# Two-key attention, gated expert mixture, linear layer and LSTM over chunks

A Trainium2 kernel in raw Bass, and a series of changes to it. Each change is traced through the code, then its result is given.

The sequence is cut into four chunks of 256 time steps; for each chunk the tensor engine makes attention, shared and routed expert units, a linear layer and the LSTM gate inputs `xz`, which go to a DRAM scratch and come back in small pieces through `staged`, all but each chunk's first eight steps, which are copied there from `xz_sb`. The LSTM runs one time step at a time: `pe` puts gate sums in banks 0 to 2, DVE transposes them into banks 3 and 4, ACT applies the sigmoids and tanhs, and DVE updates `cell_b` and `h_ring`. While one chunk's LSTM runs, `job` computes the next chunk's expert, linear and first gate-input products in `bank[7]`, one tile per time step. Five engine programs run in parallel and are ordered only by counting semaphores such as `xz_out`, `t_if`, `hid` and `cell`, several of which `pool` or a memset starts at 1. After every eight steps `pool` adds `h_ring` to `stream`, which `sp` later stores to `y`.

## The inputs

The reference program's inputs, by name, type and shape:

~~~text
x: float32 [2, 1024, 256]
cond_1024: float32 [2, 256]
L0_cond_W_q: float32 [256, 256]
L0_cond_b_q: float32 [256]
L0_cond_W_kv: float32 [256, 512]
L0_cond_b_kv: float32 [512]
L0_cond_no_op_k: float32 [1, 16, 1, 16]
L0_cond_no_op_v: float32 [1, 16, 1, 16]
L0_cond_W_proj: float32 [256, 256]
L0_cond_b_proj: float32 [256]
L1_cond_router_w: float32 [8, 256]
L1_cond_router_t_w: float32 [8, 256]
L1_cond_router_bias: float32 [8]
L1_cond_sw1: float32 [512, 256]
L1_cond_sw3: float32 [512, 256]
L1_cond_sw2: float32 [256, 512]
L1_cond_rw1: float32 [8, 128, 256]
L1_cond_rw2: float32 [8, 256, 128]
L2_cond_weight_matrix: float32 [512, 256]
L2_cond_W_proj: float32 [256, 256]
L2_cond_b_proj: float32 [256]
L3_cond_Wx: float32 [256, 1024]
L3_cond_Wh: float32 [256, 1024]
L3_cond_b: float32 [1024]
~~~

## The kernel

This version passes the check below. Parts that the changes do not touch are left out, as marked.

~~~python
from contextlib import ExitStack
import concourse.bass as bass
from concourse import mybir
F32 = mybir.dt.float32
ALU = mybir.AluOpType
ACT = mybir.ActivationFunctionType
AX = mybir.AxisListType
P = 128
B, T, D = 2, 1024, 256
C = D // P
HEADS = 16
HS = 512
MS = HS // P
E = 8
G4 = 4 * D
TOP_K = 2
EPS = 1e-9
CT = 256
CHUNKS = T // CT
NT = B * CT
Q = NT // P
HALVES = CT // P
XZ_COLS = 512
NXZ = Q * (G4 // XZ_COLS)
U_COLS = 64
Q_ORDER = tuple(range(0, Q, HALVES)) + tuple(q for q in range(Q) if q % HALVES)
XZ_BANKS = (7, 0, 1, 2, 3, 4)
LIN_BANKS = (4, 7)
U = 8
ITERS = T // U
HU = U // 2
J = 4
HC = D // J
GI, GF, GO, GC = 0, 1, 2, 3
CITERS = CT // U
STORES = 2
UPS = E + 2 * MS
UNITS = MS + E
OUTS = UNITS // 2
JOBS = UPS + C * OUTS
DOWN = 2 * UPS
SIDE_XZ = 2
assert HU == Q and C == 2 and JOBS + C + SIDE_XZ == CITERS
SMALL = {}
def _pack_small():
    at = 0
    for name, width in (("cond", C * B), ("b_q", C), ("b_kv", 2 * C), ("no_k", C), ("no_v", C),
                        ("b_proj", C), ("b_proj2", C), ("router", C * E), ("router_t", C * E),
                        ("router_bias", E), ("head", C * HEADS), ("before", E * E), ("ident", 16)):
        SMALL[name] = (at, at + width)
        at += width
    return at
N_SMALL = _pack_small()
def cond_stack_kernel(nc, x, small, wkv, wq, wproj, moe, wu, we, wproj2, wx, wh, bias_z, y):
    ctx = ExitStack()
    with ctx:
        def sb(name, shape):
            return ctx.enter_context(nc.sbuf_tensor(name, shape, F32))
        def sem(name):
            return ctx.enter_context(nc.semaphore(name))
        xz_dram = nc.dram_tensor("xz_scratch", (B, T, G4), F32).ap()
        comb_dram = nc.dram_tensor("comb_scratch", (CHUNKS, NT * E), F32).ap()
# ... lines 63 to 73 left out
        def part(name, pattern=None, **kw):
            ap = small_sb[:, SMALL[name][0]:SMALL[name][1]]
            return ap.rearrange(pattern, **kw) if pattern else ap
# ... lines 77 to 126 left out
        hidden = sb("hidden", [P, UNITS, NT])
        xz_sb = sb("xz_sb", [P, Q, G4])
        staged = sb("staged", [P, 2, 4, D])
        blocks = sb("blocks", [P, 2, P])
# ... lines 131 to 133 left out
        bank = [ctx.enter_context(nc.psum_tensor(f"bank{n}", [P, 512], F32)) for n in range(8)]
        t_if_b = bank[3][:, 0:3 * HC].rearrange("p (g c r) -> p g c r", g=3, r=32)
        t_c_b = bank[4][:, 0:HC].rearrange("p (c r) -> p c r", r=32)
        cell_b = bank[5][:, 0:4 * C * B].rearrange("p (v q k) -> p v q k", v=2, k=2)
        g_pairs = bank[6][:, 0:4 * C * B].rearrange("p (v q k) -> p v q k", v=2, k=2)
        c_tanh = bank[6][:, 4 * C * B:6 * C * B].rearrange("p (v q) -> p v q", v=2)
        small_in = sem("small_in")
        x_in = [sem(f"x_in{i}") for i in range(CHUNKS)]
        w_in = {n: sem(f"{n}_in") for n in ("wkv", "wq", "wproj", "up", "down", "wu", "we", "wproj2",
                                            "wx", "wh", "bias_z")}
        kv_made = sem("kv_made")
        kv_out = sem("kv_out")
        diff_made = sem("diff_made")
        heads_made = sem("heads_made")
        u_made = sem("u_made")
        u_out = sem("u_out")
        rep_made = sem("rep_made")
        score_made = sem("score_made")
        score_out = sem("score_out")
        value_made = sem("value_made")
        value_out = sem("value_out")
        term_made = sem("term_made")
# ... lines 156 to 209 left out
        side_gelu = sem("side_gelu")
        y_stored = sem("y_stored")
        block = ctx.enter_context(nc.Block())
        @block.sync
        def _(sp):
            sp.dma_start(small_sb[:, :], small).then_inc(small_in, 16)
            for name, dst, src in (("wkv", wkv_sb, wkv), ("wq", wq_sb, wq), ("wproj", wproj_sb, wproj),
                                   ("up", moe_sb[:, 0:DOWN, :], moe[:, 0:DOWN, :]),
                                   ("down", moe_sb[:, DOWN:, :], moe[:, DOWN:, :]), ("we", we_sb, we),
                                   ("wx", wx_sb, wx), ("bias_z", bias_z_sb, bias_z), ("wh", wh_sb, wh)):
                sp.dma_start(dst[:], src).then_inc(w_in[name], 16)
            def keep_gates(m):
                sp.wait_ge(comb_out, m + 1)
                sp.dma_start(comb_dram[m:m + 1, :].rearrange("a (q p e) -> p (a q) e", q=Q, e=E),
                             comb[:, :, :]).then_inc(comb_stored, 16)
            def spread(m):
                sp.dma_start(comb_all[:, :, :].rearrange("p n e -> p (n e)"),
                             comb_dram[bass.ds(m, 1), :].partition_broadcast(P).rearrange("p a n -> p (a n)")
                             ).then_inc(comb_in, 16)
            def gate_inputs(m):
                rows = [sp.snap(m * CT + half * P) for half in range(HALVES)]
                tiles = [sp.snap(m * NXZ + 2 * (at + 1)) for at in range(Q)]
                for at, q in enumerate(Q_ORDER):
                    b, half = q // HALVES, q % HALVES
                    sp.wait_ge(xz_out, tiles[at])
                    if half == 0:
                        for n in range(2):
                            sp.dma_start(staged[b * HU:(b + 1) * HU, n, :, :].rearrange("p g d -> p (g d)"),
                                         xz_sb[n * HU:(n + 1) * HU, q, :]).then_inc(staged_in[n], 16)
                    sp.dma_start(xz_dram[b, bass.ds(rows[half], P), :],
                                 xz_sb[:, q, :]).then_inc(xz_stored[q], 16)
            def gate_inputs_stored(m):
                stored = sp.snap(m * 16 + 32)
                for q in range(Q):
                    sp.wait_ge(xz_stored[q], stored)
            def stage(used, n, at):
                sp.wait_ge(staged_used[n], used)
                for b in range(B):
                    sp.dma_start(staged[b * HU:(b + 1) * HU, n, :, :].rearrange("p g d -> p (g d)"),
                                 xz_dram[b, bass.ds(at, HU), :]).then_inc(staged_in[n], 16)
            def bring(used, n, block_):
                sp.wait_ge(block_used[n], used)
                sp.dma_start(blocks[:, n, :], moe_sb[:, bass.ds(block_, 1), :].rearrange("p a n -> p (a n)")
                             ).then_inc(block_in[n], 16)
            def rounds(i, first, length, job=None):
                with sp.Fori(0, length) as k:
                    at = [sp.snap(i * CT + k * U + (first * U + U + n * HU)) for n in range(2)]
                    used = sp.snap(i * CITERS + k + (first + 1))
                    if job is not None:
                        jobs = sp.snap(i * JOBS + k + (job + 1))
                        block_ = [sp.snap(k * 2 + (2 * job + n)) for n in range(2)]
                    for n in range(2):
                        stage(used, n, at[n])
                        if job is not None:
                            bring(jobs, n, block_[n])
            per_store = CITERS // STORES
            def store(i, piece):
                at, count = sp.snap(i * CT + piece * per_store * U), sp.snap(
                    i * CITERS + ((piece + 1) * per_store + 1))
                sp.wait_ge(added, count)
                sp.dma_start(y[:, :, :, bass.ds(at, per_store * U)],
                             stream[:, :, :, bass.ds(at, per_store * U)]).then_inc(y_stored, 16)
            keep_gates(0)
            sp.wait_ge(comb_stored, 32)
            spread(0)
            for m in range(1, CHUNKS):
                keep_gates(m)
            sp.wait_ge(w_in["up"], 16)
            for n in range(2):
                bring(1, n, n)
            sp.wait_ge(staged_clear, 1)
            gate_inputs(0)
            with sp.Fori(0, CHUNKS - 1) as i:
                chunk_, scaled = sp.snap(i + 1), sp.snap(i * E + E)
                gate_inputs_stored(i)
                sp.wait_ge(w_in["down"], 16)
                sp.wait_ge(comb_stored, 16 * (CHUNKS + 1))
                sp.wait_ge(expert_out, scaled)
                spread(chunk_)
# ... lines 289 to 300 left out
                gate_inputs(i + 1)
            gate_inputs_stored(CHUNKS - 1)
            for piece in range(STORES):
                rounds(CHUNKS - 1, piece * per_store, per_store - piece)
                store(CHUNKS - 1, piece)
            sp.wait_ge(y_stored, 16 * STORES * CHUNKS)
        @block.gpsimd
        def _(pool):
            pool.sem_inc(x3_kept, 1)
            for q in range(Q):
                pool.sem_inc(xz_stored[q], 16)
            pool.sem_inc(added, 1)
            pool.sem_inc(comb_stored, 16)
            pool.sem_inc(x1_kept, 1)
            for n in range(2):
                pool.sem_inc(block_used[n], 1)
            pool.sem_inc(expert_taken, 1)
            pool.sem_inc(unit_taken, 1)
            pool.memset(staged[:, :, :, :], 0.0).then_inc(staged_clear, 1)
            with pool.Fori(0, CHUNKS) as i:
                pool.wait_ge(x1_out, i * C + C)
                pool.tensor_copy(stream[:, :, :, bass.ds(i * CT, CT)],
                                 x1[:, :, :].rearrange("p c (b t) -> p c b t", b=B)).then_inc(x1_kept, 1)
            def keep(m):
                pool.wait_ge(x3_out, m * (C * B) + C * B)
                pool.tensor_copy(stream[:, :, :, bass.ds(m * CT, CT)],
                                 x3[:, :, :].rearrange("p c (b t) -> p c b t", b=B)).then_inc(x3_kept, 1)
            def add(m, it):
                pool.wait_ge(x3_kept, m + 2)
                pool.wait_ge(hid, it * U + U + 1)
                out = stream[:, :, :, bass.ds(it * U, U)].rearrange("p c b t -> p (c b) t")
                pool.tensor_tensor(out, out, h_ring[:, :, :, :].rearrange("p u c b -> p (c b) u"),
                                   ALU.add).then_inc(added, 1)
            keep(0)
            with pool.Fori(0, CHUNKS - 1) as i:
                with pool.Fori(0, CITERS) as k:
                    add(i, i * CITERS + k)
                keep(i + 1)
            with pool.Fori(0, CITERS) as k:
                add(CHUNKS - 1, k + (CHUNKS - 1) * CITERS)
        @block.scalar
        def _(act):
            for i in range(CHUNKS):
                times = slice(i * CT, (i + 1) * CT)
                act.dma_start(stream[:, :, :, times], x[:, :, :, times]).then_inc(x_in[i], 16)
                if i == 0:
                    act.dma_start(wproj2_sb[:], wproj2).then_inc(w_in["wproj2"], 16)
                    act.dma_start(wu_sb[:], wu).then_inc(w_in["wu"], 16)
            act.preload_act_table_set("sigmoid_and_others")
            act.wait_ge(small_in, 16)
            def weigh(i):
                act.wait_ge(d_made, i + 1)
                if i > 0:
                    act.wait_ge(attn_made, i * C)
                for b in range(B):
                    nc.scalar.activation(w1[:, b, :], bank[0][0:HEADS, b * CT:(b + 1) * CT], ACT.Sigmoid,
                                         bias=score_b[:, b:b + 1]).then_inc(w1_out, 1)
            def gate(i):
                act.wait_ge(s_in_out, i + 1)
                if i > 0:
                    act.wait_ge(comb_out, i)
                nc.scalar.activation(s_all[:, :, :].rearrange("p q e -> p (q e)"),
                                     s_in[:, :, :].rearrange("p q e -> p (q e)"), ACT.Sigmoid).then_inc(s_out, 1)
            def shared_gate(m):
                act.wait_ge(up_made, m + 1)
                if m >= 2:
                    act.wait_ge(gated_out, m - 1)
                nc.scalar.activation(sig[:, m % 2, :], bank[4 + 2 * (m % 2)][:, :],
                                     ACT.Sigmoid).then_inc(sig_out, 1)
# ... lines 370 to 388 left out
            gate(3)
            def steps(it, side=None):
                begun = [act.snap(it * U + u + 2) for u in range(U)]
                for u in range(U):
                    if side and u in side:
                        side[u]()
                    par, now = u % 2, begun[u]
                    act.wait_ge(t_if, now)
                    nc.scalar.activation(if_act[:, par, :, :, 0], t_if_b[:, 0:2, :, 0:B],
                                         ACT.Sigmoid).then_inc(a_if, 1)
                    act.wait_ge(t_c, now)
                    nc.scalar.activation(g_pairs[:, par, :, 1], t_c_b[:, :, 0:B], ACT.Tanh).then_inc(a_c, 1)
                    act.wait_ge(t_o, now)
                    nc.scalar.activation(o_act[:, par, :], t_if_b[:, 2, :, 0:B], ACT.Sigmoid).then_inc(a_o, 1)
                    act.wait_ge(cell, now)
                    nc.scalar.activation(c_tanh[:, par, :], cell_b[:, par, :, 1],
                                         ACT.Tanh).then_inc(cell_tanh, 1)
# ... lines 406 to 408 left out
                    def take_expert():
                        act.wait_ge(block_used[1], i * JOBS + e + 2)
                        nc.scalar.activation(hidden[:, bass.ds(e + MS, 1), :].rearrange("p a n -> p (a n)"),
                                             bank[7][:, :], ACT.Copy).then_inc(expert_taken, 1)
# ... lines 413 to 418 left out
                    def take_gate():
                        act.wait_ge(block_used[1], i * JOBS + m * 2 + (E + 2))
                        nc.scalar.activation(gate_in[:, :], bank[7][:, :], ACT.Copy).then_inc(gate_taken, 1)
                    def side_sigmoid():
                        act.wait_ge(gate_taken, i * MS + m + 1)
                        nc.scalar.activation(sig[:, 0, :], gate_in[:, :], ACT.Sigmoid).then_inc(side_sig, 1)
# ... lines 425 to 431 left out
        def _(dve):
            def pairs(ap):
                return ap.unsqueeze(2).to_broadcast([P, C, B])
# ... lines 435 to 445 left out
            for dst, src in ((k_heads, k_diff), (v_heads, v_diff)):
                for m in range(C):
                    nc.vector.tensor_tensor(dst[:, m, :, :],
                                            head[:, m, :].unsqueeze(1).to_broadcast([P, B, HEADS]),
                                            src[:, m, :].unsqueeze(2).to_broadcast([P, B, HEADS]),
                                            ALU.mult).then_inc(heads_made, 1)
            dve.wait_ge(score_made, 1)
            nc.vector.tensor_copy(score_w[:, :, :, :].rearrange("p c b h -> p (c b h)"),
                                  bank[1][:, 0:C * B * HEADS]).then_inc(score_out, 1)
            nc.vector.tensor_copy(score_b[:, :], bank[2][0:HEADS, 0:B]).then_inc(score_out, 1)
            dve.wait_ge(value_made, 1)
            nc.vector.tensor_copy(value_w[:, :, :].rearrange("h b d -> h (b d)"),
                                  bank[3][0:HEADS, :]).then_inc(value_out, 1)
            dve.wait_ge(value_made, 2)
            nc.vector.tensor_tensor(attn_b[:, :], bank[4][:, 0:C], b_proj, ALU.add).then_inc(value_out, 1)
            dve.wait_ge(value_out, 2)
            def attended(i):
                dve.wait_ge(x1_kept, i + 1)
                if i > 0:
                    dve.wait_ge(route_made, i)
                dve.wait_ge(x_in[i], 16)
                for c in range(C):
                    dve.wait_ge(attn_made, i * C + c + 1)
                    nc.vector.scalar_tensor_tensor(
                        out=x1[:, c, :].rearrange("p (b t) -> p b t", b=B),
                        in0=bank[1 + c][:, :].rearrange("p (b t) -> p b t", b=B), scalar=attn_b[:, c:c + 1],
                        in1=stream[:, c, :, i * CT:(i + 1) * CT], op0=ALU.add, op1=ALU.add).then_inc(x1_out, 1)
            def route(i):
                if i == 0:
# ... lines 475 to 477 left out
                    dve.wait_ge(term_out, 1)
                else:
                    dve.wait_ge(s_out, i)
                dve.wait_ge(route_made, i + 1)
# ... lines 482 to 488 left out
                def step(ins):
                    done[0] += 1
                    ins.then_inc(top_step, 1)
                    dve.wait_ge(top_step, i * steps + done[0])
# ... lines 493 to 520 left out
            def shared_units(m):
                pair = 4 + 2 * (m % 2)
                dve.wait_ge(sig_out, m + 1)
                nc.vector.tensor_tensor(gated[:, m % 2, :], sig[:, m % 2, :], bank[pair][:, :],
                                        ALU.mult).then_inc(gated_out, 1)
                dve.wait_ge(gated_out, m + 1)
                nc.vector.tensor_tensor(hidden[:, m, :], gated[:, m % 2, :], bank[pair + 1][:, :],
                                        ALU.mult).then_inc(shared_out, 1)
            def scale(e):
                nc.vector.tensor_tensor(hidden[:, MS + e, :], hidden[:, MS + e, :], comb_all[:, :, e],
                                        ALU.mult).then_inc(expert_out, 1)
            def layer2(m, c, src):
                nc.vector.scalar_tensor_tensor(out=x2[:, c, :].rearrange("p (b t) -> p b t", b=B),
                                               in0=src[:, :].rearrange("p (b t) -> p b t", b=B),
                                               scalar=1.0 / (1 + TOP_K),
                                               in1=stream[:, c, :, bass.ds(m * CT, CT)], op0=ALU.mult,
                                               op1=ALU.add).then_inc(x2_out, 1)
            def layer3(m, c, src):
                dve.wait_ge(x3_kept, m + 1)
                dve.wait_ge(lin_made, m * C + c + 1)
                for b in range(B):
                    cols = slice(b * CT, (b + 1) * CT)
                    nc.vector.scalar_tensor_tensor(out=x3[:, c, cols], in0=src[:, cols],
                                                   scalar=cond_out[:, c, b:b + 1], in1=x2[:, c, cols],
                                                   op0=ALU.add, op1=ALU.add).then_inc(x3_out, 1)
            def gate_inputs(m, first):
                for n in range(first, NXZ):
                    b = XZ_BANKS[n - first] if first else n % 4
                    q, g = Q_ORDER[n // 2], n % 2
                    cols = slice(g * XZ_COLS, (g + 1) * XZ_COLS)
                    if g == 0:
                        dve.wait_ge(xz_stored[q], m * 16 + 16)
                    dve.wait_ge(xz_made, m * NXZ + n + 1)
                    nc.vector.tensor_tensor(xz_sb[:, q, cols], bank[b][:, :], bias_z_sb[:, cols],
                                            ALU.add).then_inc(xz_out, 1)
            def scale_made(e):
                dve.wait_ge(gelu_out, e + 1)
                scale(e)
            attended(0)
            route(0)
# ... lines 561 to 581 left out
            gates(3)
            dve.wait_ge(x1_kept, CHUNKS + 1)
            for c in range(C):
                dve.wait_ge(moe_made, c + 1)
                layer2(0, c, bank[4 + c])
            dve.wait_ge(w_in["bias_z"], 16)
            dve.wait_ge(cond_done, 1)
            for c in range(C):
                layer3(0, c, bank[LIN_BANKS[c]])
            gate_inputs(0, 0)
            dve.wait_ge(xz_out, NXZ)
            nc.vector.memset(bank[0][:, :], 0.0).then_inc(t_if, 1)
            nc.vector.memset(bank[1][:, :], 0.0).then_inc(t_c, 1)
            nc.vector.memset(bank[2][:, :], 0.0).then_inc(t_o, 1)
            nc.vector.memset(bank[6][:, 0:6 * C * B], 0.0)
            nc.vector.memset(bank[5][:, 0:4 * C * B], 0.0).then_inc(cell, 1)
            nc.vector.tensor_copy(h_ring[:, U - 1, :, :], cond).then_inc(hid, 1)
            def steps(it, side=None):
                added_count = dve.snap(it + 1)
                count = [dve.snap(it * U + u + 1) for u in range(U)]
                for u in range(U):
                    if side and u in side:
                        side[u]()
                    par, now = u % 2, count[u]
                    if u == 0:
                        dve.wait_ge(added, added_count)
                    dve.wait_ge(z_if, now)
                    nc.vector.transpose(bank[3][:, 0:2 * HC], bank[0][:, 0:2 * HC]).then_inc(t_if, 1)
                    dve.wait_ge(z_c, now)
                    nc.vector.transpose(bank[4][:, 0:HC], bank[1][:, 0:HC]).then_inc(t_c, 1)
                    dve.wait_ge(a_if, now)
                    dve.wait_ge(cell, now)
                    nc.vector.tensor_tensor(if_act[:, par, 0, :, 1], if_act[:, par, 1, :, 0],
                                            cell_b[:, 1 - par, :, 1], ALU.mult).then_inc(kept, 1)
                    dve.wait_ge(z_o, now)
                    nc.vector.transpose(bank[3][:, 2 * HC:3 * HC], bank[2][:, 0:HC]).then_inc(t_o, 1)
                    dve.wait_ge(a_c, now)
                    dve.wait_ge(kept, now)
                    nc.vector.tensor_tensor_scan(cell_b[:, par, :, :].rearrange("p q k -> p (q k)"),
                                                 g_pairs[:, par, :, :].rearrange("p q k -> p (q k)"),
                                                 if_act[:, par, 0, :, :].rearrange("p q k -> p (q k)"), 0.0,
                                                 ALU.mult, ALU.add).then_inc(cell, 1)
                    dve.wait_ge(cell_tanh, now)
                    dve.wait_ge(a_o, now)
                    nc.vector.tensor_tensor(h_ring[:, u, :, :].rearrange("p c b -> p (c b)"), o_act[:, par, :],
                                            c_tanh[:, par, :], ALU.mult).then_inc(hid, 1)
            def job_made(i, k):
                dve.wait_ge(block_used[1], i * JOBS + k + 2)
            with dve.Fori(0, CHUNKS - 1) as i:
                with dve.Fori(0, E) as e:
                    steps(i * CITERS + e)
                with dve.Fori(0, MS) as m:
                    def side_scale(n):
                        def run():
                            dve.wait_ge(side_gelu, i + 1)
                            dve.wait_ge(comb_in, i * 16 + 32)
                            units = hidden[:, bass.ds(m * 2 + (MS + n), 1), :].rearrange("p a n -> p (a n)")
                            nc.vector.tensor_tensor(units, units,
                                                    comb_all[:, :, bass.ds(m * 2 + n, 1)
                                                             ].rearrange("p n a -> p (n a)"),
                                                    ALU.mult).then_inc(expert_out, 1)
                        return run
                    def side_gate():
                        dve.wait_ge(side_sig, i * MS + m + 1)
                        nc.vector.tensor_tensor(gated[:, 0, :], sig[:, 0, :], gate_in[:, :],
                                                ALU.mult).then_inc(side_gated, 1)
                    def take_unit():
                        job_made(i, m * 2 + (E + 1))
                        dve.wait_ge(side_gated, i * MS + m + 1)
                        nc.vector.tensor_tensor(hidden[:, bass.ds(m, 1), :].rearrange("p a n -> p (a n)"),
                                                gated[:, 0, :], bank[7][:, :], ALU.mult).then_inc(unit_taken, 1)
                    steps(i * CITERS + m * 2 + E, {3: side_scale(0), 5: side_scale(1)})
                    steps(i * CITERS + m * 2 + (E + 1), {2: side_gate, U - 1: take_unit})
                for c in range(C):
                    def take_out():
                        job_made(i, UPS + c * OUTS + OUTS - 1)
                        layer2(i + 1, c, bank[7])
                    first = UPS + c * OUTS
                    with dve.Fori(0, OUTS - 1) as k:
                        steps(i * CITERS + k + first)
                    steps(i * CITERS + first + OUTS - 1, {U - 1: take_out})
                for c in range(C):
                    steps(i * CITERS + JOBS + c, {U - 1: lambda: layer3(i + 1, c, bank[7])})
                with dve.Fori(0, SIDE_XZ) as g:
                    def take_xz():
                        dve.wait_ge(xz_stored[Q_ORDER[0]], i * 16 + 32)
                        dve.wait_ge(xz_made, i * NXZ + g + (NXZ + 1))
                        cols = bass.ds(g * XZ_COLS, XZ_COLS)
                        nc.vector.tensor_tensor(xz_sb[:, Q_ORDER[0], cols], bank[7][:, :],
                                                bias_z_sb[:, cols], ALU.add).then_inc(xz_out, 1)
                    steps(i * CITERS + g + (JOBS + C), {U - 1: take_xz})
                gate_inputs(i + 1, SIDE_XZ)
                dve.wait_ge(xz_out, i * NXZ + 2 * NXZ)
            with dve.Fori(0, CITERS) as k:
                steps(k + (CHUNKS - 1) * CITERS)
        @block.tensor
        def _(pe):
            pe.wait_ge(small_in, 16)
            pe.wait_ge(w_in["wkv"], 16)
            for m in range(2 * C):
                for c in range(C):
                    last = nc.tensor.matmul(bank[0][:, m * B:(m + 1) * B], wkv_sb[:, c, m * P:(m + 1) * P],
                                            cond[:, c, :], start=(c == 0), stop=(c == C - 1))
            last.then_inc(kv_made, 1)
            pe.wait_ge(w_in["wq"], 16)
            pe.wait_ge(heads_made, C)
            for c in range(C):
                for m in range(C):
                    nc.tensor.matmul(bank[1][:, c * B * HEADS:(c + 1) * B * HEADS],
                                     wq_sb[:, m, c * P:(c + 1) * P],
                                     k_heads[:, m, :, :].rearrange("p b h -> p (b h)"),
                                     start=(m == 0), stop=(m == C - 1))
            for b in range(B):
                for m in range(C):
                    last = nc.tensor.matmul(bank[2][0:HEADS, b:b + 1], k_heads[:, m, b, :], b_q[:, m:m + 1],
                                            start=(m == 0), stop=(m == C - 1))
            last.then_inc(score_made, 1)
            def scores(i):
                pe.wait_ge(x_in[i], 16)
                if i > 0:
                    pe.wait_ge(w1_out, i * B)
                for b in range(B):
                    for c in range(C):
                        last = nc.tensor.matmul(bank[0][0:HEADS, b * CT:(b + 1) * CT], score_w[:, c, b, :],
                                                stream[:, c, b, i * CT:(i + 1) * CT],
                                                start=(c == 0), stop=(c == C - 1))
                last.then_inc(d_made, 1)
            def attend(i):
                pe.wait_ge(w1_out, i * B + B)
                if i > 0:
                    pe.wait_ge(x1_out, i * C)
                for c in range(C):
                    for b in range(B):
                        last = nc.tensor.matmul(bank[1 + c][:, b * CT:(b + 1) * CT],
                                                value_w[:, b, c * P:(c + 1) * P], w1[:, b, :],
                                                start=True, stop=True)
                    last.then_inc(attn_made, 1)
            def route(i):
                pe.wait_ge(x1_out, i * C + C)
                if i > 0:
                    pe.wait_ge(s_in_out, i)
                for q in range(Q):
                    for c in range(C):
                        last = nc.tensor.matmul(bank[3][:, q * E:(q + 1) * E], x1[:, c, q * P:(q + 1) * P],
                                                router[:, c, :], start=(c == 0), stop=(c == C - 1))
                last.then_inc(route_made, 1)
            def shared_units(m):
                pair = 4 + 2 * (m % 2)
                if m >= 2:
                    pe.wait_ge(shared_out, m - 1)
                for w in range(2):
                    for c in range(C):
                        last = nc.tensor.matmul(bank[pair + w][:, :].rearrange("p (b t) -> p b t", b=B),
                                                moe_sb[:, 2 * (E + 2 * m + w) + c, :], stream[:, c, :, 0:CT],
                                                start=(c == 0), stop=(c == C - 1))
                last.then_inc(up_made, 1)
            def expert_units(e):
                if e < 4:
                    pe.wait_ge(shared_out, MS - 1 if e < 2 else MS)
                else:
                    pe.wait_ge(gelu_out, e - 3)
                for c in range(C):
                    last = nc.tensor.matmul(bank[4 + e % 4][:, :].rearrange("p (b t) -> p b t", b=B),
                                            moe_sb[:, 2 * e + c, :], stream[:, c, :, 0:CT],
                                            start=(c == 0), stop=(c == C - 1))
                last.then_inc(hid_made, 1)
            pe.wait_ge(score_out, 2)
            scores(0)
            pe.wait_ge(w_in["wproj"], 16)
            pe.wait_ge(heads_made, 2 * C)
            for b in range(B):
                for m in range(C):
                    last = nc.tensor.matmul(bank[3][0:HEADS, b * D:(b + 1) * D], v_heads[:, m, b, :],
                                            wproj_sb[:, m, :], start=(m == 0), stop=(m == C - 1))
            last.then_inc(value_made, 1)
            for c in range(C):
                for m in range(C):
                    last = nc.tensor.matmul(bank[4][:, c:c + 1], wproj_sb[:, m, c * P:(c + 1) * P],
                                            no_v[:, m:m + 1], start=(m == 0), stop=(m == C - 1))
            last.then_inc(value_made, 1)
            pe.wait_ge(rep_made, 1)
            for b in range(B):
                for c in range(C):
                    last = nc.tensor.matmul(bank[5][:, b * E:(b + 1) * E], cond_rep[:, c, b, :],
                                            router_t[:, c, :], start=(c == 0), stop=(c == C - 1))
            last.then_inc(term_made, 1)
# ... lines 768 to 770 left out
            scores(1)
            pe.wait_ge(w_in["up"], 16)
            pe.wait_ge(x1_kept, 2)
            pe.wait_ge(term_out, 1)
# ... lines 775 to 784 left out
            pe.wait_ge(s_in_out, 3)
            pe.wait_ge(w_in["wproj2"], 16)
            for m in range(C):
                for c in range(C):
# ... lines 789 to 794 left out
            expert_units(1)
            pe.wait_ge(w_in["wu"], 16)
            pe.wait_ge(u_out, C)
            for c in range(C):
# ... lines 799 to 808 left out
            for e in range(5, E):
                expert_units(e)
            pe.wait_ge(w_in["down"], 16)
            pe.wait_ge(shared_out, MS)
            pe.wait_ge(gelu_out, 6)
            for c in range(C):
                for k in range(UNITS):
                    if c == 0 and k >= MS:
                        pe.wait_ge(expert_out, k - MS + 1)
                    last = nc.tensor.matmul(bank[4 + c][:, :], moe_sb[:, DOWN + c * UNITS + k, :],
                                            hidden[:, k, :], start=(k == 0), stop=(k == UNITS - 1))
                last.then_inc(moe_made, 1)
            def gate_inputs(m, first):
                for n in range(first, NXZ):
                    q, g = Q_ORDER[n // 2], n % 2
                    b = XZ_BANKS[n - first] if first else n % 4
                    if first == 0 and n >= 4:
                        pe.wait_ge(xz_out, m * NXZ + n - 3)
                    if first and n == first:
                        pe.wait_ge(xz_out, m * NXZ + first)
                    if first and n == first + 1:
                        pe.wait_ge(hid, m * CT + 1)
                    for c in range(C):
                        last = nc.tensor.matmul(bank[b][:, :], x3[:, c, q * P:(q + 1) * P],
                                                wx_sb[:, c, g * XZ_COLS:(g + 1) * XZ_COLS],
                                                start=(c == 0), stop=(c == C - 1))
                    last.then_inc(xz_made, 1)
            pe.wait_ge(w_in["we"], 16)
            pe.wait_ge(w_in["wx"], 16)
            pe.wait_ge(s_in_out, CHUNKS)
            pe.wait_ge(x2_out, C)
            for c in range(C):
                for k in range(C):
                    last = nc.tensor.matmul(bank[LIN_BANKS[c]][:, :], we_sb[:, k, c * P:(c + 1) * P],
                                            x2[:, k, :], start=(k == 0), stop=(k == C - 1))
                last.then_inc(lin_made, 1)
            pe.wait_ge(x3_out, C * B)
            gate_inputs(0, 0)
            wh_v = wh_sb[:, :, :].rearrange("p c (g j m) -> p c g j m", g=4, j=J)
            staged_v = staged[:, :, :, :].rearrange("p n g (j m) -> p n g j m", j=J)
            groups = ((bank[0], GI, GF + 1, z_if, t_if), (bank[1], GC, GC + 1, z_c, t_c),
                      (bank[2], GO, GO + 1, z_o, t_o))
            pe.wait_ge(w_in["wh"], 16)
            def steps(it, side=None):
                count = [pe.snap(it * U + u + 1) for u in range(U)]
                both = pe.snap(it * (16 * B) + 16 * B)
                for u in range(U):
                    now, prev, n, k = count[u], (u - 1) % U, u // HU, u % HU
                    if k == 0:
                        pe.wait_ge(staged_in[n], both)
                    for z, g0, g1, _, taken in groups:
                        pe.wait_ge(taken, now)
                        for j in range(J):
                            last = nc.tensor.matmul(
                                z[32 * j:32 * j + B, 0:(g1 - g0) * HC].rearrange("p (g m) -> p g m", m=HC),
                                ident[:, k:k + HU + 1:HU], staged_v[:, n, g0:g1, j, :],
                                start=True, stop=False, skip_group_check=True)
                    if k == HU - 1:
                        last.then_inc(staged_used[n], 1)
                    if side:
                        side(u)
                    pe.wait_ge(hid, now)
                    for z, g0, g1, made, _ in groups:
                        for c in range(C):
                            for j in range(J):
                                last = nc.tensor.matmul(
                                    z[32 * j:32 * j + B, 0:(g1 - g0) * HC].rearrange("p (g m) -> p g m", m=HC),
                                    h_ring[:, prev, c, :], wh_v[:, c, g0:g1, j, :],
                                    start=False, stop=(c == C - 1), skip_group_check=True)
                        last.then_inc(made, 1)
            def job(u, lhs, rhs, start=True, stop=True, ready=None, count=None, made=None):
                n, tile = u // Q, u % Q
                if tile == 0 and count is not None:
                    pe.wait_ge(block_in[n], count * 16 + 16)
                if u == 0:
                    ready()
                last = nc.tensor.matmul(bank[7][:, tile * P:(tile + 1) * P], lhs(n), rhs(n, tile),
                                        start=start and u == 0, stop=stop and n == 1, skip_group_check=True)
                if tile == Q - 1 and count is not None:
                    last.then_inc(block_used[n], 1)
                elif u == U - 1:
                    last.then_inc(made, 1)
            def brought(n):
                return blocks[:, n, :]
            with pe.Fori(0, CHUNKS - 1) as i:
                def tokens(n, tile):
                    return stream[:, n, tile // HALVES, bass.ds(i * CT + (CT + tile % HALVES * P), P)]
# ... lines 896 to 900 left out
                    def bank_free():
                        pe.wait_ge(expert_taken, i * E + E + 1)
                        pe.wait_ge(unit_taken, i * MS + m + 1)
# ... lines 904 to 909 left out
                    def out(r, start, stop, ready=None):
                        def units(n, tile):
                            return hidden[:, bass.ds(r * 2 + n, 1), tile * P:(tile + 1) * P
                                          ].rearrange("p a n -> p (a n)")
                        steps(i * CITERS + c * OUTS + r + UPS, lambda u: job(
                            u, brought, units, start, stop, ready or (lambda: None),
                            count=i * JOBS + c * OUTS + r + UPS))
                    def units_ready():
                        pe.wait_ge(unit_taken, i * MS + MS + 1)
                        pe.wait_ge(expert_out, i * E + 2 * E)
                        pe.wait_ge(x2_out, i * C + c + C)
# ... lines 921 to 925 left out
                    def x2_ready():
                        pe.wait_ge(x2_out, i * C + 2 * C)
                        if c > 0:
                            pe.wait_ge(x3_out, i * (C * B) + (C * B + c * B))
# ... lines 930 to 932 left out
                with pe.Fori(0, SIDE_XZ) as g:
                    def x3_ready():
                        pe.wait_ge(x3_out, i * (C * B) + 2 * C * B)
                        pe.wait_ge(xz_out, i * NXZ + g + NXZ)
                    steps(i * CITERS + g + (JOBS + C), lambda u: job(
                        u, lambda n: x3[:, n, Q_ORDER[0] * P:(Q_ORDER[0] + 1) * P],
                        lambda n, tile: wx_sb[:, n, bass.ds(g * XZ_COLS + tile * P, P)],
                        ready=x3_ready, made=xz_made))
                gate_inputs(i + 1, SIDE_XZ)
                pe.wait_ge(xz_out, i * NXZ + (2 * NXZ - 2))
            with pe.Fori(0, CITERS) as k:
                steps(k + (CHUNKS - 1) * CITERS)
_INS = ("x", "small", "wkv", "wq", "wproj", "moe", "wu", "we", "wproj2", "wx",
        "wh", "bias_z")
def kernel(**inputs):
    import numpy as np
# ... lines 949 to 951 left out
    def fold_rows(w):
        n = w.shape[1]
        return w.reshape(4, 2, 32, n).transpose(0, 2, 1, 3).reshape(P, C, n)
    def fold_cols(w):
        n = w.shape[0]
        return w.reshape(n, 4, 2, 32).transpose(0, 2, 1, 3).reshape(n, D)
    def plain_rows(w):
        return w.reshape(-1, P, w.shape[1]).transpose(1, 0, 2)
    def vector(v):
        return plain_rows(v.reshape(-1, 1))[:, :, 0]
# ... lines 962 to 1005 left out
    for name in _INS:
        v = np.ascontiguousarray(arrays[name])
        feed[f"in_{name}"] = v
        args.append(nc.dram_tensor(f"in_{name}", v.shape, mybir.dt.from_np(v.dtype), kind="ExternalInput").ap())
    args.append(nc.dram_tensor("out_y", (P, C, B, T), F32, kind="ExternalOutput").ap())
# ... lines 1011 to 1016 left out
~~~

## The check

Each version is built for the chip and then run in the instruction-level simulator with its race detector on. The run must end, and the outputs must be finite and agree with the reference within bounds. A version can fail by a data race (a PSUM bank conflict among them), a semaphore race, a deadlock, NaN or inf, wrong values, a read of memory that it has not written, or a refusal by the build. The simulator fills memory that was never written with NaN and refuses most reads of bytes that still belong to an earlier tile.

## Change 1, to the kernel above

~~~diff
--- before.py
+++ after.py
@@ -24,6 +24,7 @@
 NXZ = Q * (G4 // XZ_COLS)
 U_COLS = 64
 Q_ORDER = tuple(range(0, Q, HALVES)) + tuple(q for q in range(Q) if q % HALVES)
+FIRST_XZ_BANKS = (0, 1, 2, 7, 5, 6, 3, 4)
 XZ_BANKS = (7, 0, 1, 2, 3, 4)
 LIN_BANKS = (4, 7)
 U = 8
@@ -213,8 +214,12 @@
         @block.sync
         def _(sp):
             sp.dma_start(small_sb[:, :], small).then_inc(small_in, 16)
-            for name, dst, src in (("wkv", wkv_sb, wkv), ("wq", wq_sb, wq), ("wproj", wproj_sb, wproj),
+            for name, dst, src in (("wkv", wkv_sb, wkv), ("wq", wq_sb, wq)):
+                sp.dma_start(dst[:], src).then_inc(w_in[name], 16)
+            sp.dma_start(stream[:, :, :, 0:CT], x[:, :, :, 0:CT]).then_inc(x_in[0], 16)
+            for name, dst, src in (("wproj", wproj_sb, wproj),
                                    ("up", moe_sb[:, 0:DOWN, :], moe[:, 0:DOWN, :]),
+                                   ("wproj2", wproj2_sb, wproj2), ("wu", wu_sb, wu),
                                    ("down", moe_sb[:, DOWN:, :], moe[:, DOWN:, :]), ("we", we_sb, we),
                                    ("wx", wx_sb, wx), ("bias_z", bias_z_sb, bias_z), ("wh", wh_sb, wh)):
                 sp.dma_start(dst[:], src).then_inc(w_in[name], 16)
@@ -310,6 +315,8 @@
             for q in range(Q):
                 pool.sem_inc(xz_stored[q], 16)
             pool.sem_inc(added, 1)
+            for free in (t_if, t_c, t_o):
+                pool.sem_inc(free, 1)
             pool.sem_inc(comb_stored, 16)
             pool.sem_inc(x1_kept, 1)
             for n in range(2):
@@ -340,12 +347,10 @@
                 add(CHUNKS - 1, k + (CHUNKS - 1) * CITERS)
         @block.scalar
         def _(act):
-            for i in range(CHUNKS):
+            act.wait_ge(w_in["wq"], 16)
+            for i in range(1, CHUNKS):
                 times = slice(i * CT, (i + 1) * CT)
                 act.dma_start(stream[:, :, :, times], x[:, :, :, times]).then_inc(x_in[i], 16)
-                if i == 0:
-                    act.dma_start(wproj2_sb[:], wproj2).then_inc(w_in["wproj2"], 16)
-                    act.dma_start(wu_sb[:], wu).then_inc(w_in["wu"], 16)
             act.preload_act_table_set("sigmoid_and_others")
             act.wait_ge(small_in, 16)
             def weigh(i):
@@ -545,7 +550,7 @@
                                                    op0=ALU.add, op1=ALU.add).then_inc(x3_out, 1)
             def gate_inputs(m, first):
                 for n in range(first, NXZ):
-                    b = XZ_BANKS[n - first] if first else n % 4
+                    b = XZ_BANKS[n - first] if first else FIRST_XZ_BANKS[n]
                     q, g = Q_ORDER[n // 2], n % 2
                     cols = slice(g * XZ_COLS, (g + 1) * XZ_COLS)
                     if g == 0:
@@ -590,9 +595,6 @@
                 layer3(0, c, bank[LIN_BANKS[c]])
             gate_inputs(0, 0)
             dve.wait_ge(xz_out, NXZ)
-            nc.vector.memset(bank[0][:, :], 0.0).then_inc(t_if, 1)
-            nc.vector.memset(bank[1][:, :], 0.0).then_inc(t_c, 1)
-            nc.vector.memset(bank[2][:, :], 0.0).then_inc(t_o, 1)
             nc.vector.memset(bank[6][:, 0:6 * C * B], 0.0)
             nc.vector.memset(bank[5][:, 0:4 * C * B], 0.0).then_inc(cell, 1)
             nc.vector.tensor_copy(h_ring[:, U - 1, :, :], cond).then_inc(hid, 1)
@@ -610,7 +612,6 @@
                     dve.wait_ge(z_c, now)
                     nc.vector.transpose(bank[4][:, 0:HC], bank[1][:, 0:HC]).then_inc(t_c, 1)
                     dve.wait_ge(a_if, now)
-                    dve.wait_ge(cell, now)
                     nc.vector.tensor_tensor(if_act[:, par, 0, :, 1], if_act[:, par, 1, :, 0],
                                             cell_b[:, 1 - par, :, 1], ALU.mult).then_inc(kept, 1)
                     dve.wait_ge(z_o, now)
@@ -622,7 +623,6 @@
                                                  if_act[:, par, 0, :, :].rearrange("p q k -> p (q k)"), 0.0,
                                                  ALU.mult, ALU.add).then_inc(cell, 1)
                     dve.wait_ge(cell_tanh, now)
-                    dve.wait_ge(a_o, now)
                     nc.vector.tensor_tensor(h_ring[:, u, :, :].rearrange("p c b -> p (c b)"), o_act[:, par, :],
                                             c_tanh[:, par, :], ALU.mult).then_inc(hid, 1)
             def job_made(i, k):
@@ -821,9 +821,7 @@
             def gate_inputs(m, first):
                 for n in range(first, NXZ):
                     q, g = Q_ORDER[n // 2], n % 2
-                    b = XZ_BANKS[n - first] if first else n % 4
-                    if first == 0 and n >= 4:
-                        pe.wait_ge(xz_out, m * NXZ + n - 3)
+                    b = XZ_BANKS[n - first] if first else FIRST_XZ_BANKS[n]
                     if first and n == first:
                         pe.wait_ge(xz_out, m * NXZ + first)
                     if first and n == first + 1:
@@ -849,11 +847,14 @@
             groups = ((bank[0], GI, GF + 1, z_if, t_if), (bank[1], GC, GC + 1, z_c, t_c),
                       (bank[2], GO, GO + 1, z_o, t_o))
             pe.wait_ge(w_in["wh"], 16)
+            pe.wait_ge(xz_out, 4)
             def steps(it, side=None):
                 count = [pe.snap(it * U + u + 1) for u in range(U)]
                 both = pe.snap(it * (16 * B) + 16 * B)
                 for u in range(U):
                     now, prev, n, k = count[u], (u - 1) % U, u // HU, u % HU
+                    if side:
+                        side(u)
                     if k == 0:
                         pe.wait_ge(staged_in[n], both)
                     for z, g0, g1, _, taken in groups:
@@ -865,8 +866,6 @@
                                 start=True, stop=False, skip_group_check=True)
                     if k == HU - 1:
                         last.then_inc(staged_used[n], 1)
-                    if side:
-                        side(u)
                     pe.wait_ge(hid, now)
                     for z, g0, g1, made, _ in groups:
                         for c in range(C):
~~~

The change moves several loads to `sp`, spreads the first `gate_inputs` over eight banks, replaces three memsets with `pool.sem_inc`, drops DVE waits on `cell` and `a_o`, and runs `side(u)` earlier. Two things are to be checked: whether `xz_out` at 4 covers every bank `pe` writes before its first `hid` wait, and whether remaining waits order the reads of `cell_b` and `o_act` behind their writes.

In the first `gate_inputs`, `pe` fills banks 0, 1, 2, 7, 5, 6, 3, 4, each once. DVE reads them in that order, one `xz_out` count per read. DVE's queue is strict FIFO (the Trainium skill, PSUM page), so 4 means that banks 0, 1, 2 and 7 have been read. `pool.sem_inc` already satisfies the first `taken` wait of 1. Before `pe.wait_ge(hid, now)`, `side(0)` writes `bank[7]` and the staged matmuls write `bank[0]` to `bank[2]`: exactly those four. The transposes read all 128 partitions, which n = 0 to 2 filled without the memsets. The dropped waits for n >= 4 are not needed: no bank is reused, and `pe` has already awaited the earlier readers of banks 3 to 7 through `s_in_out`, `expert_out`, `x2_out` and `x3_out`.

The `kept` product reads the `cell_b` half that the previous scan wrote. One step earlier DVE waited for `cell_tanh`, and ACT issues that tanh only after `cell` has counted that scan. For the first step, the memset of `bank[5]` precedes the `hid` copy, which `pe` awaits before `z_if`, which DVE awaits.

`o_act` is written by a sigmoid that stands ahead of the `cell_tanh` instruction in ACT's FIFO queue, so `cell_tanh` at `now` covers it.

Verdict: it passes the check.

Result: the version passed the check.

## Change 2, to the kernel above

~~~diff
--- before.py
+++ after.py
@@ -24,7 +24,6 @@
 NXZ = Q * (G4 // XZ_COLS)
 U_COLS = 64
 Q_ORDER = tuple(range(0, Q, HALVES)) + tuple(q for q in range(Q) if q % HALVES)
-XZ_BANKS = (7, 0, 1, 2, 3, 4)
 LIN_BANKS = (4, 7)
 U = 8
 ITERS = T // U
@@ -138,7 +137,7 @@
         g_pairs = bank[6][:, 0:4 * C * B].rearrange("p (v q k) -> p v q k", v=2, k=2)
         c_tanh = bank[6][:, 4 * C * B:6 * C * B].rearrange("p (v q) -> p v q", v=2)
         small_in = sem("small_in")
-        x_in = [sem(f"x_in{i}") for i in range(CHUNKS)]
+        x_in = sem("x_in")
         w_in = {n: sem(f"{n}_in") for n in ("wkv", "wq", "wproj", "up", "down", "wu", "we", "wproj2",
                                             "wx", "wh", "bias_z")}
         kv_made = sem("kv_made")
@@ -340,13 +339,9 @@
                 add(CHUNKS - 1, k + (CHUNKS - 1) * CITERS)
         @block.scalar
         def _(act):
-            for i in range(CHUNKS):
-                times = slice(i * CT, (i + 1) * CT)
-                act.dma_start(stream[:, :, :, times], x[:, :, :, times]).then_inc(x_in[i], 16)
-                if i == 0:
-                    act.dma_start(wproj2_sb[:], wproj2).then_inc(w_in["wproj2"], 16)
-                    act.dma_start(wu_sb[:], wu).then_inc(w_in["wu"], 16)
-            act.preload_act_table_set("sigmoid_and_others")
+            act.dma_start(wproj2_sb[:], wproj2).then_inc(w_in["wproj2"], 16)
+            act.dma_start(wu_sb[:], wu).then_inc(w_in["wu"], 16)
+            act.dma_start(stream[:, :, :, :], x).then_inc(x_in, 16)
             act.wait_ge(small_in, 16)
             def weigh(i):
                 act.wait_ge(d_made, i + 1)
@@ -459,11 +454,11 @@
             dve.wait_ge(value_made, 2)
             nc.vector.tensor_tensor(attn_b[:, :], bank[4][:, 0:C], b_proj, ALU.add).then_inc(value_out, 1)
             dve.wait_ge(value_out, 2)
+            dve.wait_ge(x_in, 16)
             def attended(i):
                 dve.wait_ge(x1_kept, i + 1)
                 if i > 0:
                     dve.wait_ge(route_made, i)
-                dve.wait_ge(x_in[i], 16)
                 for c in range(C):
                     dve.wait_ge(attn_made, i * C + c + 1)
                     nc.vector.scalar_tensor_tensor(
@@ -545,13 +540,12 @@
                                                    op0=ALU.add, op1=ALU.add).then_inc(x3_out, 1)
             def gate_inputs(m, first):
                 for n in range(first, NXZ):
-                    b = XZ_BANKS[n - first] if first else n % 4
                     q, g = Q_ORDER[n // 2], n % 2
                     cols = slice(g * XZ_COLS, (g + 1) * XZ_COLS)
                     if g == 0:
                         dve.wait_ge(xz_stored[q], m * 16 + 16)
                     dve.wait_ge(xz_made, m * NXZ + n + 1)
-                    nc.vector.tensor_tensor(xz_sb[:, q, cols], bank[b][:, :], bias_z_sb[:, cols],
+                    nc.vector.tensor_tensor(xz_sb[:, q, cols], bank[n % 4][:, :], bias_z_sb[:, cols],
                                             ALU.add).then_inc(xz_out, 1)
             def scale_made(e):
                 dve.wait_ge(gelu_out, e + 1)
@@ -671,7 +665,6 @@
                                                 bias_z_sb[:, cols], ALU.add).then_inc(xz_out, 1)
                     steps(i * CITERS + g + (JOBS + C), {U - 1: take_xz})
                 gate_inputs(i + 1, SIDE_XZ)
-                dve.wait_ge(xz_out, i * NXZ + 2 * NXZ)
             with dve.Fori(0, CITERS) as k:
                 steps(k + (CHUNKS - 1) * CITERS)
         @block.tensor
@@ -696,8 +689,19 @@
                     last = nc.tensor.matmul(bank[2][0:HEADS, b:b + 1], k_heads[:, m, b, :], b_q[:, m:m + 1],
                                             start=(m == 0), stop=(m == C - 1))
             last.then_inc(score_made, 1)
+            pe.wait_ge(w_in["wproj"], 16)
+            pe.wait_ge(heads_made, 2 * C)
+            for b in range(B):
+                for m in range(C):
+                    last = nc.tensor.matmul(bank[3][0:HEADS, b * D:(b + 1) * D], v_heads[:, m, b, :],
+                                            wproj_sb[:, m, :], start=(m == 0), stop=(m == C - 1))
+            last.then_inc(value_made, 1)
+            for c in range(C):
+                for m in range(C):
+                    last = nc.tensor.matmul(bank[4][:, c:c + 1], wproj_sb[:, m, c * P:(c + 1) * P],
+                                            no_v[:, m:m + 1], start=(m == 0), stop=(m == C - 1))
+            last.then_inc(value_made, 1)
             def scores(i):
-                pe.wait_ge(x_in[i], 16)
                 if i > 0:
                     pe.wait_ge(w1_out, i * B)
                 for b in range(B):
@@ -821,15 +825,10 @@
             def gate_inputs(m, first):
                 for n in range(first, NXZ):
                     q, g = Q_ORDER[n // 2], n % 2
-                    b = XZ_BANKS[n - first] if first else n % 4
-                    if first == 0 and n >= 4:
+                    if n >= 4:
                         pe.wait_ge(xz_out, m * NXZ + n - 3)
-                    if first and n == first:
-                        pe.wait_ge(xz_out, m * NXZ + first)
-                    if first and n == first + 1:
-                        pe.wait_ge(hid, m * CT + 1)
                     for c in range(C):
-                        last = nc.tensor.matmul(bank[b][:, :], x3[:, c, q * P:(q + 1) * P],
+                        last = nc.tensor.matmul(bank[n % 4][:, :], x3[:, c, q * P:(q + 1) * P],
                                                 wx_sb[:, c, g * XZ_COLS:(g + 1) * XZ_COLS],
                                                 start=(c == 0), stop=(c == C - 1))
                     last.then_inc(xz_made, 1)
@@ -938,8 +937,9 @@
                         u, lambda n: x3[:, n, Q_ORDER[0] * P:(Q_ORDER[0] + 1) * P],
                         lambda n, tile: wx_sb[:, n, bass.ds(g * XZ_COLS + tile * P, P)],
                         ready=x3_ready, made=xz_made))
+                pe.wait_ge(hid, i * CT + CT + 1)
                 gate_inputs(i + 1, SIDE_XZ)
-                pe.wait_ge(xz_out, i * NXZ + (2 * NXZ - 2))
+                pe.wait_ge(xz_out, i * NXZ + 2 * NXZ)
             with pe.Fori(0, CITERS) as k:
                 steps(k + (CHUNKS - 1) * CITERS)
 _INS = ("x", "small", "wkv", "wq", "wproj", "moe", "wu", "we", "wproj2", "wx",
~~~

The change loads `stream` in one DMA under a single `x_in`, drops the table preload, adds a value projection ahead of `scores`, and uses `bank[n % 4]` throughout `gate_inputs`. Two things are to be checked: whether `scores` reads `stream` only after `x_in` reaches 16, and whether every value-projection write of `bank[3]` and `bank[4]` is ordered against the DVE reads into `value_w` and `attn_b`.

`stream` is now written by one DMA on ACT's queue, `act.dma_start(stream[:, :, :, :], x).then_inc(x_in, 16)`. The only wait on `x_in` is DVE's, placed after `dve.wait_ge(value_out, 2)`; the one in `scores` is gone. Before `scores(0)`, `pe` waits for `small_in`, `wkv`, `wq`, `heads_made`, `wproj` and `score_out` at 2. The loads among these are other DMAs, issued by `sp`. DVE raises `heads_made` and `score_out` before its own `x_in` wait. None carries `x_in` to `pe`, so the first score matmul reads `stream[:, c, b, 0:256]` while the DMA may still be writing it. The Trainium skill's DMA page says only the full 16 means that the data has landed.

The value projection is now issued twice: the copy after `scores(0)` stays. The first copy lifts `value_made` to 2, which releases DVE's reads of `bank[3]` and `bank[4]`, and the second copy writes both banks again without waiting for `value_out`. That is a second race, but it stands behind `scores(0)` in `pe`'s program, so the unguarded read of `stream` is met first.

Verdict: it fails with a data race.

Result: the version failed with a data race.

~~~text
RaceCondition: Single-core race (core 0)
READ(stream) without proper synchronization with prior op WRITE(stream) that updates x_in to 16, but this READ only waited on x_in >= 0. The prior op is SDMA packets on HWDGE queue of Activation (qActDynamicHW) engines 0,1,2,3,4,5,6,7,8,9,10,11,12,13,14,15 (#2 on engine 0).
Prior Instruction I-566 : ACT DMACopy out=[dt.float32@stream_set:[[4096, 128], [1, 4096]]] in=[dt.float32@in_x_set:[[4096, 128], [1, 4096]]] queue=qActDynamicHW mode=Copy oob_is_err=True cce_op=AluOpType.bypass single_packet=False ant_dge_precooked=True  update:S[x_in]+=16
[cut]
~~~

## Change 3, on top of change 1

~~~diff
--- before.py
+++ after.py
@@ -24,7 +24,6 @@
 NXZ = Q * (G4 // XZ_COLS)
 U_COLS = 64
 Q_ORDER = tuple(range(0, Q, HALVES)) + tuple(q for q in range(Q) if q % HALVES)
-FIRST_XZ_BANKS = (0, 1, 2, 7, 5, 6, 3, 4)
 XZ_BANKS = (7, 0, 1, 2, 3, 4)
 LIN_BANKS = (4, 7)
 U = 8
@@ -315,8 +314,6 @@
             for q in range(Q):
                 pool.sem_inc(xz_stored[q], 16)
             pool.sem_inc(added, 1)
-            for free in (t_if, t_c, t_o):
-                pool.sem_inc(free, 1)
             pool.sem_inc(comb_stored, 16)
             pool.sem_inc(x1_kept, 1)
             for n in range(2):
@@ -550,7 +547,7 @@
                                                    op0=ALU.add, op1=ALU.add).then_inc(x3_out, 1)
             def gate_inputs(m, first):
                 for n in range(first, NXZ):
-                    b = XZ_BANKS[n - first] if first else FIRST_XZ_BANKS[n]
+                    b = XZ_BANKS[n - first] if first else n % 4
                     q, g = Q_ORDER[n // 2], n % 2
                     cols = slice(g * XZ_COLS, (g + 1) * XZ_COLS)
                     if g == 0:
@@ -595,6 +592,9 @@
                 layer3(0, c, bank[LIN_BANKS[c]])
             gate_inputs(0, 0)
             dve.wait_ge(xz_out, NXZ)
+            nc.vector.memset(bank[0][:, :], 0.0).then_inc(t_if, 1)
+            nc.vector.memset(bank[1][:, :], 0.0).then_inc(t_c, 1)
+            nc.vector.memset(bank[2][:, :], 0.0).then_inc(t_o, 1)
             nc.vector.memset(bank[6][:, 0:6 * C * B], 0.0)
             nc.vector.memset(bank[5][:, 0:4 * C * B], 0.0).then_inc(cell, 1)
             nc.vector.tensor_copy(h_ring[:, U - 1, :, :], cond).then_inc(hid, 1)
@@ -616,8 +616,8 @@
                                             cell_b[:, 1 - par, :, 1], ALU.mult).then_inc(kept, 1)
                     dve.wait_ge(z_o, now)
                     nc.vector.transpose(bank[3][:, 2 * HC:3 * HC], bank[2][:, 0:HC]).then_inc(t_o, 1)
+                    dve.wait_ge(kept, now)
                     dve.wait_ge(a_c, now)
-                    dve.wait_ge(kept, now)
                     nc.vector.tensor_tensor_scan(cell_b[:, par, :, :].rearrange("p q k -> p (q k)"),
                                                  g_pairs[:, par, :, :].rearrange("p q k -> p (q k)"),
                                                  if_act[:, par, 0, :, :].rearrange("p q k -> p (q k)"), 0.0,
@@ -821,7 +821,9 @@
             def gate_inputs(m, first):
                 for n in range(first, NXZ):
                     q, g = Q_ORDER[n // 2], n % 2
-                    b = XZ_BANKS[n - first] if first else FIRST_XZ_BANKS[n]
+                    b = XZ_BANKS[n - first] if first else n % 4
+                    if first == 0 and n >= 4:
+                        pe.wait_ge(xz_out, m * NXZ + n - 3)
                     if first and n == first:
                         pe.wait_ge(xz_out, m * NXZ + first)
                     if first and n == first + 1:
@@ -847,7 +849,6 @@
             groups = ((bank[0], GI, GF + 1, z_if, t_if), (bank[1], GC, GC + 1, z_c, t_c),
                       (bank[2], GO, GO + 1, z_o, t_o))
             pe.wait_ge(w_in["wh"], 16)
-            pe.wait_ge(xz_out, 4)
             def steps(it, side=None):
                 count = [pe.snap(it * U + u + 1) for u in range(U)]
                 both = pe.snap(it * (16 * B) + 16 * B)
~~~

The change returns the first `gate_inputs` to `bank[n % 4]` with its `xz_out` waits, restores three memsets in place of `pool.sem_inc`, removes `pe.wait_ge(xz_out, 4)`, and swaps two DVE waits. Two things are to be checked: whether `t_if`, `t_c` and `t_o` hold `pe` off `bank[0]` to `bank[2]` until DVE has finished there, and whether `bank[7]` is free when `job` first writes it.

The loop over `free` on `pool` is gone, so the first count of `t_if`, `t_c` and `t_o` comes from the memsets of `bank[0]`, `bank[1]` and `bank[2]`. DVE issues these after `dve.wait_ge(xz_out, NXZ)`, when all eight reads are done. The first staged matmuls wait for `taken` at 1, bank by bank, so each follows its memset without `pe.wait_ge(xz_out, 4)`. At u = 1 the wait is for 2, which the first transpose supplies. Within `gate_inputs(0, 0)`, n = 4 to 7 reuse banks 0 to 3 and wait for `xz_out` at 1 to 4, the read of n - 4 each time.

`side(0)` runs ahead of the `taken` waits, so these do not protect `bank[7]`. But n % 4 is never 7. The bank's last use before the job is the linear layer with c = 1, which DVE reads in `layer3`. `pe.wait_ge(x3_out, C * B)` asks for 4, all of the first chunk's `layer3` instructions, before `gate_inputs(0, 0)` and so before the job. The swapped waits on `kept` and `a_c` still both stand ahead of the scan.

Verdict: it passes the check.

Result: the version passed the check.
